# A change to a kernel

A Trainium2 kernel in raw Bass. Each change is traced through the code before it is run; then its result is given, and at the end why.

## The inputs

From the reference program:

~~~python
kernel_name = 'mk_seq_preln_d2_jaxref_r8_3e2ecb'
~~~

The reference program's inputs, by name, type and shape:

~~~text
L0_attn_inputs: float32 [4, 512, 128]
L0_attn_A: float32 [128]
L0_attn_BC: float32 [128, 128]
L0_ffn_wqkv: float32 [2, 128, 1536]
L0_ffn_q_scale: float32 [2, 64]
L0_ffn_k_scale: float32 [2, 64]
L0_ffn_wo: float32 [2, 512, 128]
L0_ffn_ln_g: float32 [2, 128]
L0_ffn_ln_b: float32 [2, 128]
L0_ffn_w1: float32 [2, 128, 682]
L0_ffn_b1: float32 [2, 682]
L0_ffn_w2: float32 [2, 341, 128]
L0_ffn_b2: float32 [2, 128]
L1_attn_Wq: float32 [128, 128]
L1_attn_bq: float32 [128]
L1_attn_Wk: float32 [128, 128]
L1_attn_bk: float32 [128]
L1_attn_Wv: float32 [128, 1024]
L1_attn_bv: float32 [1024]
L1_attn_gamma: float32 [128]
L1_attn_beta: float32 [128]
L1_ffn_gate_w: float32 [128, 32]
L1_ffn_shared_gate_w: float32 [128, 256]
L1_ffn_shared_up_w: float32 [128, 256]
L1_ffn_shared_down_w: float32 [256, 128]
L1_ffn_routed_gate_w: float32 [32, 128, 256]
L1_ffn_routed_up_w: float32 [32, 128, 256]
L1_ffn_routed_down_w: float32 [32, 256, 128]
~~~

## The kernel

This version passes the check below. Parts that the changes do not touch are left out, as marked.

~~~python
import concourse.bass as bass
from concourse import mybir
from contextlib import ExitStack
FP = mybir.dt.float32
BF = mybir.dt.bfloat16
I32 = mybir.dt.int32
U32 = mybir.dt.uint32
ALU = mybir.AluOpType
ACT = mybir.ActivationFunctionType
AX = mybir.AxisListType
P = 128
BATCH, SEQ = 4, 512
TOK = BATCH * SEQ
NT = SEQ // P
TILES = TOK // P
# ... lines 16 to 22 left out
HID, HC = 341, 3
HW = -(-HID // HC)
VW = DH + 1
H1, DK = 8, 16
GRP = 8
VG = P // GRP
PARTS = 6
RUNS = ((0, 0, 0, 3), (3, 0, 1, 2), (5, 0, 2, 1))
LEAD = 22
KS = PARTS * DK
NSH = 3
EXP, INTER = 32, 256
IC = INTER // P
SLOT_TILES = TILES + EXP - 1
# ... lines 37 to 43 stand in the diff
def after(it, per_pair, n):
    return it * per_pair + max(n, 0) + 1
COUNTED = {
    "DVE": ("ln_stats", "ln_mv", "ln_out", "scanned", "x1", "hT_hi", "ssq", "root", "normed", "rot_a", "rotated", "smax", "diffed", "o_rec",
            "o_norm", "y_att", "hs_top", "acted", "y_out"),
    "Pool": ("ln_eps", "ln_rstd", "ssq_c", "newton", "rnormed", "rot_bb", "based_y", "based"),
    "ACT": ("hT_lo", "squared", "length", "v_sb", "qkT_sb", "exped", "oT_sb", "hnT_sb", "gelued"),
    "PE": ("xnT_mm", "bc_mm", "yT_mm", "qk_mm", "v_mm", "qkT_mm", "s_mm", "pT_mm", "o_mm", "oT_mm", "wo_mm", "hnT_mm",
           "up_mm", "down_mm"),
}
def build(nc, A, out):
    with ExitStack() as ctx:
        def sb(name, shape, dt=FP):
            return ctx.enter_context(nc.sbuf_tensor(name, shape, dt))
# ... lines 58 to 62 left out
        region_r = sb("region_r", [P, 2 * 4096])
        used = {}
        def part(region, width, dt=FP):
# ... lines 66 to 69 left out
        KZW = WIN + SEQ
        kz = [part(region_a, HP * 2 * KZW).rearrange("p (h z t) -> p h z t", h=HP, z=2) for _ in range(2)]
        v_al = [part(region_a, NT * HEADS * VW).rearrange("p (t h d) -> p t h d", t=NT, h=HEADS) for _ in range(2)]
        sq = part(region_a, 2 * INNER)
        hnT = [part(region_a, SEQ), sq[:, 0:SEQ]]
        ZEROS = 4 * ROW
        zeros = part(region_a, ZEROS)
        wqkv = [part(region_d, 3 * INNER) for _ in range(LAYERS)]
        wo = [part(region_d, 4 * P).rearrange("p (c n) -> p c n", c=4) for _ in range(LAYERS)]
        w1 = [part(region_d, 2 * HC * HW).rearrange("p (g c n) -> p g c n", g=2, c=HC) for _ in range(LAYERS)]
        w2 = [part(region_d, HC * P).rearrange("p (c n) -> p c n", c=HC) for _ in range(LAYERS)]
        tab_c, tab_s = (part(region_d, LAYERS * NT * 2 * DH).rearrange("p (l t z d) -> p l t z d", l=LAYERS, t=NT, z=2)
                        for _ in range(2))
        qT = [part(region_b, HP * SEQ).rearrange("p (h t) -> p h t", h=HP) for _ in range(2)]
        v_off = [part(region_b, NT * HEADS * VW).rearrange("p (t h d) -> p t h d", t=NT, h=HEADS) for _ in range(2)]
        sdiff = [part(region_b, HEADS * P).rearrange("p (h k) -> p h k", h=HEADS) for _ in range(2)]
# ... lines 86 to 90 left out
        xr = sb("xr", [P, TILES, P])
        y = [sb(f"y{s}", [P, NT, P]) for s in range(2)]
        hT = [sb(f"hT{s}", [P, SEQ]) for s in range(2)]
# ... lines 94 to 98 left out
        ybase = rot_b[:, 0:SEQ].rearrange("p (t c) -> p t c", t=NT)
        gel = rot_b[0:HW, SEQ:2 * SEQ]
        ident = sb("ident", [P, P])
        ident_b = sb("ident_b", [P, P], BF)
        mask_b = sb("mask_b", [P, 2, P], BF)
# ... lines 104 to 117 left out
        length = part(region_a, 2 * HEADS)
        root = part(region_a, 2 * HEADS)
        newton = part(region_a, 2 * HEADS)
# ... lines 121 to 123 left out
        def stack(region, at):
            return region[:, at:at + H1 * SEQ // 2].bitcast(BF).rearrange("p (h t) -> p h t", h=H1)
        half_st = H1 * SEQ // 2
        qst = [stack(region_b, 0), stack(region_b, half_st), stack(region_r, 0)]
        kst = [stack(region_b, 2 * half_st), stack(region_b, 3 * half_st), stack(region_r, half_st)]
        pt = [region_r[:, 4096 + i * 2048:4096 + (i + 1) * 2048].rearrange("p (h t) -> p h t", h=4) for i in range(2)]
        qk_parts = [region_b[:, 4 * half_st + i * 768:4 * half_st + (i + 1) * 768].bitcast(BF)
                    .rearrange("p (r t) -> p r t", r=3) for i in range(2)]
        wq, wk, wvg, bvg = (part(region_a, P) for _ in range(4))
        wv_raw, bv_raw = region_r[:, 2048:3072], region_r[:, 3072:4096]
        z1, xn1 = y[0], hT[0]
        qk_f = [pts[0][:, i * 4:(i + 1) * 4, :].rearrange("p h q -> p (h q)") for i in range(2)]
        v1 = [pts[1][:, :, :].rearrange("p h q -> p (h q)").rearrange("p (t h g) -> p t h g", t=NT, h=H1),
              rot_b[:, :].rearrange("p (t h g) -> p t h g", t=NT, h=H1),
              region_a[:, V1_AT:V1_AT + 1024].rearrange("p (t h g) -> p t h g", t=NT, h=H1)]
        at_sb = [oT[i][:, :, :].rearrange("p c t -> p (c t)") for i in range(2)]
# ... lines 140 to 145 stand in the diff
        mneg = [sb(f"mneg{i}", [P, H1 * NT]) for i in range(2)]
        shift_r = hT[1][0:H1 * NT, 0:P]
        shift_p = hT[1][0:H1 * NT, P:P + NSH * P // 2].bitcast(BF).rearrange("p (r t) -> p r t", r=NSH)
        arec = sb("arec", [P, 2, 16])
        def part_of(z, r):
            return qk_parts[z][:, 2 - r if z else r, :]
        parts_dram = nc.dram_tensor("parts_dram", (2, 3, P, SEQ), BF).ap()
        wgu = region_a[:, :].rearrange("p (e n) -> p e n", e=EXP)
        wd = region_d[:, 0:EXP * IC * P].rearrange("p (e c n) -> p e c n", e=EXP, c=IC)
        rows_m = region_b[:, half_st:half_st + TILES * ROW].rearrange("p (t c) -> p t c", t=TILES)
        h_m = rows_m[:, :, 0:P]
        hT_m = region_b[:, 3 * half_st:4 * half_st]
        sg, su = region_r[:, 0:256], region_r[:, 256:512]
        sd = region_r[:, 512:768].rearrange("p (c n) -> p c n", c=IC)
        consts, tri_f = region_r[:, 768:896 + TILES], region_r[:, 896 + TILES:1024 + TILES]
        tri = region_r[:, 1040:1104].bitcast(BF)
        ones_b = region_r[:, 1104:1168].bitcast(BF)
        slot_id = region_r[:, 1168:1168 + AHEAD].bitcast(U32)
        hot = region_r[:, 1184:1440].bitcast(BF).rearrange("p (t e) -> p t e", t=TILES)
        silu_s = qk_f
        act_s = [region_b[:, at:at + 1024].rearrange("p (c t) -> p c t", c=IC) for at in (5120, 9344)]
        y_g = region_b[:, 0:2048].rearrange("p (t c) -> p t c", t=TILES)
        m1, m2 = region_r[:, 2048:2560], region_r[:, 2560:3072]
        m3 = region_r[0:1, 3072:3072 + (LOOP_TILES + AHEAD) * EXP]
        rows_in = [pts[1][:, :, :].rearrange("p h q -> p (h q)")[:, i * ROW:(i + 1) * ROW] for i in range(AHEAD)]
        xs_in_sb = [rows_in[i][:, 0:P] for i in range(AHEAD)]
        xsT = [region_r[:, 5632 + i * P:5632 + (i + 1) * P] for i in range(2)]
        silu_r = [region_r[:, 5888 + i * INTER:5888 + (i + 1) * INTER] for i in range(2)]
        act_r = [region_r[:, 6400 + i * INTER:6400 + (i + 1) * INTER] for i in range(2)]
        actT = [region_r[:, 6912 + i * INTER:6912 + (i + 1) * INTER] for i in range(2)]
        ys = [region_r[:, 7424 + i * P:7424 + (i + 1) * P] for i in range(AHEAD)]
        rmax, rev2, esc, score, slot_f = (region_b[:, 8608 + i * TILES:8608 + (i + 1) * TILES] for i in range(5))
        slot_i = region_b[:, 8688:8704].bitcast(U32)
        ntile, incl, base_e = (region_b[:, 8704 + i * EXP:8704 + (i + 1) * EXP] for i in range(3))
# ... lines 180 to 186 stand in the diff
        mask_f = region_r[:, 2048:2048 + 2 * P].rearrange("p (m k) -> p m k", m=2)
        ps = ctx.enter_context(nc.psum_tensor("ps", [P, 8 * BANK], FP))
        def bank(n, width=BANK, of=1):
            return ps[:, n * BANK:n * BANK + width * of]
        S = {n: sem(n) for n in (
            "x_in", "small_in", "w_in", "tabs", "idn", "zero_p", "masks",
            "ln_turn", "norm_turn", "v_turn", "ln_stats", "ln_mv", "ln_eps", "ln_rstd", "ln_out",
            "xnT_mm", "scanned", "bc_mm", "x1", "y_in", "yT_mm", "hT_lo", "hT_hi",
            "qk_mm", "v_mm", "squared", "ssq", "ssq_c", "length", "root", "newton", "rnormed", "normed", "rot_a", "rot_bb", "rotated",
            "v_sb", "qkT_mm", "qkT_sb", "s_mm", "smax", "diffed", "pT_mm", "exped", "o_mm",
            "o_rec", "o_norm", "oT_mm", "oT_sb", "wo_mm", "y_att", "hs_top", "based_y", "based", "hnT_mm", "hnT_sb",
            "up_mm", "gelued", "acted", "down_mm", "y_out", "stored")}
# ... lines 199 to 205 stand in the diff
        M = {n: sem("moe_" + n) for n in (
            "zeros", "zeroed", "w_gu", "w_d", "w_in", "w_gate", "lg_used", "tri", "hT_mm", "hT_sb", "logits", "step", "rmax", "esc", "hot",
            "rank_mm", "slots", "scaled", "up_mm", "silu", "acted", "down_mm", "x4s", "scattered",
            "sp_turn", "pool_turn", "ids", "xT_mm", "xT_sb", "gu_mm", "r_silu", "r_act", "actT_mm", "actT_sb", "y_mm", "y_sb", "x4")}
        xs_in = [sem(f"moe_xs_in{i}") for i in range(AHEAD)]
        gathered = [sem(f"moe_gathered{i}") for i in range(BATCH)]
        ys_out = [sem(f"moe_ys_out{i}") for i in range(AHEAD)]
        block = ctx.enter_context(nc.Block())
        def experts(engine, step):
            for r in range(AHEAD):
                step(0, r, False)
            with engine.Fori(1, PASSES - 1) as i:
                for r in range(AHEAD):
                    step(i, r, False)
            for r in range(AHEAD):
                step(PASSES - 1, r, True)
        def l1_steps():
            n = BATCH * 16
            for what, b in (("stat", 0), ("pre", 0), ("stat", 1), ("qk", 0), ("sums", 0), ("val", 0), ("pre", 1),
                            ("split", 0), ("load", 0), ("stat", 2), ("qk", 1), ("val", 1), ("split", 1), ("load", 1),
                            ("pre", 2)):
                yield what, b, 0
            early = {1: ("qk", 2), 3: ("val", 2), 4: ("split", 2), 5: ("load", 2), 6: ("stat", 3), 8: ("pre", 3),
                     10: ("qk", 3), 12: ("split", 3)}
# ... lines 230 to 257 left out
        for what, b, i in l1_steps():
# ... lines 259 to 272 left out
        def xr_tiles(it, s):
            return xr[:, bass.ds(it * (2 * NT) + s * NT, NT), :]
        @block.sync
        def _(sp):
# ... lines 277 to 283 left out
            for l in range(LAYERS):
                sp.dma_start(wqkv[l], A["wqkv"][l, :, :]).then_inc(S["w_in"], 16)
                sp.dma_start(wo[l], A["wo"][l, :, :].rearrange("(c p) n -> p c n", p=P)).then_inc(S["w_in"], 16)
                sp.dma_start(w1[l], A["w1"][l, :, :, :, :]).then_inc(S["w_in"], 16)
                sp.dma_start(w2[l][0:HW], A["w2"][l, :, :, :].rearrange("c p n -> p c n")).then_inc(S["w_in"], 16)
            for dst, src in ((wq, A["wq"]), (wk, A["wk"]), (gb1[:, :], A["gb1"]), (bqk[:, :], A["bqk"]),
                             (sel[:, :, :], A["sel"])):
                sp.dma_start(dst, src).then_inc(T["w_in"], 16)
            sp.wait_ge(M["zeros"], 1)
            n_z = SLOT_ROWS // P * ROW // ZEROS
            sp.dma_start(xs_dram.rearrange("(p r) c -> p (r c)", p=P).rearrange("p (n z) -> p n z", z=ZEROS),
                         zeros.unsqueeze(1).to_broadcast([P, n_z, ZEROS])).then_inc(M["zeroed"], 16)
            with sp.Fori(0, PAIRS) as it:
                for l in range(LAYERS):
                    for s in range(2):
                        sp.wait_ge(S["v_sb"], after(it, NUT, ut(l, s, 3) + 1))
                        sp.sem_inc(S["v_turn"], 1)
                        sp.wait_ge(S["o_mm"], after(it, NUT, ut(l, s, 3) + 1 - 2 * NT))
                        sp.dma_start(v_off[s][0:WIN, 1:NT], v_al[s][WIN:P, 0:NT - 1]).then_inc(v_off_in[s], 16)
                        sp.dma_start(v_off[s][WIN:P, :], v_al[s][0:WIN, :]).then_inc(v_off_in[s], 16)
                    for s in range(2):
                        sp.wait_ge(S["y_att"], after(it, NU, unit(l, s) + 1))
                        h = P // 2
                        sp.dma_start(hs[s][1:P, :, h:P], y[s][0:P - 1, :, h:P]).then_inc(hs_in[s], 16)
                        sp.dma_start(hs[s][0:1, 1:NT, h:P], y[s][P - 1:P, 0:NT - 1, h:P]).then_inc(hs_in[s], 16)
# ... lines 309 to 314 stand in the diff
            chunks = gu_chunks[:14] + [("down", 8 * c) for c in range(4)] + gu_chunks[14:]
            for what, b, i in l1_steps():
                k, g = b % 3, 16 * b + i
                if what == "probs" and g % 3 == 1 and chunks:
                    kind, e0 = chunks.pop(0)
                    sp.wait_ge(T["ex"], g)
                    if (kind, e0) == ("gu", 28):
                        sp.wait_ge(T["pv"], 8 * (BATCH - 1))
                        sp.wait_ge(T["v_sb"], BATCH)
                    if kind == "gu":
                        sp.dma_start(wgu[:, e0:e0 + 2, :], A["wgu"][:, e0:e0 + 2, :]).then_inc(M["w_gu"], 16)
                    else:
                        sp.dma_start(wd[:, e0:e0 + 8, :, :], A["wd"][:, e0:e0 + 8, :, :]).then_inc(M["w_d"], 16)
                if what == "probs" and g == 49:
                    sp.wait_ge(T["f_mm"], 48)
                    for dst, src in ((consts, A["consts"]), (tri_f, A["tri"]), (sg, A["sg"]), (su, A["su"]),
                                     (sd, A["sd"].rearrange("(c p) n -> p c n", p=P))):
# ... lines 332 to 337 stand in the diff
                    for z in range(2):
                        sp.wait_ge(T["parts"], 2 * b + z + 1)
                        sp.dma_start(parts_dram[z, :, :, :].rearrange("r p t -> p r t"), qk_parts[z]).then_inc(T["stored"], 16)
                if what == "load":
                    sp.wait_ge(T["stored"], 32 * (b + 1))
                    if b >= 3:
                        sp.wait_ge(T["f_mm"], 16 * (b - 2))
                    for row, at_q, at_k, n in RUNS:
                        for z, (st, at) in enumerate(((qst, at_q), (kst, at_k))):
                            sp.dma_start(st[k][row * DK:(row + n) * DK, :, :],
                                         parts_dram[z, at:at + n, :, :].rearrange("r (d h) t -> (r d) h t", h=H1))\
                              .then_inc(st_in[k], 16)
                if what == "shift":
                    sp.wait_ge(T["ms_sb"], b + 1)
                    for j in range(NSH):
                        sp.dma_start(qst[k][KS + j:KS + j + 1, :, :].rearrange("p h (q t) -> p (h q) t", q=NT),
                                     shift_p[:, j, :]).then_inc(sh_in[k], 16)
# ... lines 355 to 385 stand in the diff
            g = nc.gpsimd
            for name in COUNTED["Pool"]:
                pool.sem_inc(S[name], 1)
            g.memset(zeros, 0.0).then_inc(M["zeros"], 1)
            g.memset(ident[:, :], 0.0).then_inc(S["idn"], 1)
            pool.wait_ge(S["idn"], 1)
            g.affine_select(out=ident[:, :], in_=ident[:, :], compare_op=ALU.not_equal, fill=1.0,
                            base=0, pattern=[[-1, P]], channel_multiplier=1).then_inc(S["idn"], 1)
            g.memset(eps[:, :], EPS)
            g.memset(neg_half[:, :], -0.5).then_inc(S["idn"], 1)
            pool.wait_ge(S["idn"], 3)
            for s in range(2):
                g.memset(kz[s].rearrange("p h z t -> p (h z t)"), 0.0).then_inc(S["zero_p"], 1)
                g.memset(v_off[s].rearrange("p t h d -> p (t h d)"), 0.0).then_inc(S["zero_p"], 1)
                g.memset(v_al[s][:, :, :, DH:VW], 1.0).then_inc(S["zero_p"], 1)
            with pool.Fori(0, PAIRS) as it:
# ... lines 402 to 410 left out
                for l in range(LAYERS):
                    def clamp(u):
                        n = UT * l + u
                        pool.wait_ge(S["ssq"], after(it, NUT, n + 1))
                        pool.sem_inc(S["norm_turn"], 1)
                        g.tensor_scalar(ssum_c[:, :], ssum[:, :], 1e-24, None, ALU.max).then_inc(S["ssq_c"], 1)
                    def refine(u):
# ... lines 418 to 423 left out
                        pool.sem_inc(S["norm_turn"], 1)
# ... lines 425 to 427 left out
                    def rotate_half(u, half):
# ... lines 429 to 431 left out
                        tab = tab_s[:, l, t, :, half * 32:half * 32 + 32].unsqueeze(2).to_broadcast([P, 2, HEADS, 32])
# ... lines 433 to 435 left out
                    for u in range(UT):
                        n = UT * l + u
                        pool.wait_ge(S["normed"], after(it, NUT, n + 1))
                        pool.sem_inc(S["norm_turn"], 1)
# ... lines 440 to 446 left out
                    for s in range(2):
# ... lines 448 to 450 left out
                        bb = b2[:, l, :].unsqueeze(1).to_broadcast([P, NT, P])
# ... lines 452 to 454 left out
                            pool.wait_ge(S["based_y"], after(it, 2, s + 1))
                            last = g.tensor_tensor(ybase[:, :, :], ybase[:, :, :], xr_tiles(it, s), ALU.add)
                        last.then_inc(S["based"], 1)
            pool.wait_ge(S["y_out"], after(PAIRS, NU, 0))
            for what, b, i in l1_steps():
                if what == "stat":
                    n = b
                    pool.wait_ge(S["ln_mv"], after(PAIRS, NLN, n + 1))
                    g.tensor_tensor(var_eps[:, 0:NT], mv[:, :, 1], eps[:, 0:NT], ALU.add).then_inc(T["vv"], 1)
                    pool.wait_ge(T["vv"], 2 * b + 1)
                    g.tensor_tensor(var_eps[:, 0:NT], var_eps[:, 0:NT], eps[:, 0:NT], ALU.mult).then_inc(T["vv"], 1)
                    pool.wait_ge(T["vv"], 2 * b + 2)
                    g.tensor_tensor(var_eps[:, 0:NT], var_eps[:, 0:NT], mv[:, :, 1], ALU.add).then_inc(S["ln_eps"], 1)
# ... lines 468 to 473 stand in the diff
                        g.memset(z_pad(v1[k]), 0.0).then_inc(T["zero"], 1)
                    pool.wait_ge(T["zero"], 3)
                    for k in range(3):
                        g.memset(v1[k][:, :, :, VG:VG + 1], 1.0).then_inc(T["zero"], 1)
                if what == "split":
                    for z in range(2):
                        pool.wait_ge(T["part"], 4 * b + z + 1)
                        g.tensor_tensor(qk_f[z], qk_f[z], part_of(z, 0), ALU.subtract).then_inc(T["rest"], 1)
# ... lines 482 to 492 stand in the diff
                    g.tensor_tensor(var_eps[:, 0:NT], mv[:, :, 1], eps[:, 0:NT], ALU.add).then_inc(S["ln_eps"], 1)
                    pool.wait_ge(S["ln_eps"], after(PAIRS, NLN, n + 1))
                    g.tensor_tensor(rstd[:, :], var_eps[:, 0:NT], neg_half[:, 0:NT], ALU.pow).then_inc(S["ln_rstd"], 1)
            pool.wait_ge(M["slots"], 1)
            pool.wait_ge(M["scaled"], BATCH)
            pool.wait_ge(M["zeroed"], 16)
            for t in range(TILES):
                g.indirect_dma_start(out=xs_dram[:, :], out_offset=bass.IndirectOffsetOnAxis(ap=slot_i[:, t:t + 1], axis=0),
                                     in_=rows_m[:, t, :], in_offset=None).then_inc(M["scattered"], 16)
# ... lines 502 to 516 stand in the diff
                pool.sem_inc(M["pool_turn"], 1)
                g.indirect_dma_start(out=y_dram[:, :],
                                     out_offset=bass.IndirectOffsetOnAxis(ap=slot_id[:, r:r + 1], axis=0),
                                     in_=ys[r], in_offset=None).then_inc(ys_out[r], 16)
            experts(pool, pool_step)
        @block.scalar
        def _(a):
            act_ = nc.scalar.activation
            for name in COUNTED["ACT"]:
                a.sem_inc(S[name], 1)
            a.wait_ge(S["small_in"], 9 * 16)
            with a.Fori(0, PAIRS) as it:
                for l in range(LAYERS):
                    def lower_half(s):
                        a.wait_ge(S["yT_mm"], after(it, NU, unit(l, s) + 1))
                        act_(hT[s][0:64, :], ps[0:64, 5 * BANK:6 * BANK], ACT.Copy).then_inc(S["hT_lo"], 1)
# ... lines 533 to 542 left out
                    for u in range(UT):
                        s, t, n = u // NT, u % NT, UT * l + u
                        a.wait_ge(S["qk_mm"], after(it, NUT, n + 1))
                        a.wait_ge(S["ssq"], after(it, NUT, n))
                        act_(sq, bank((n % 2) * 2, of=2), ACT.Square).then_inc(S["squared"], 1)
                        a.wait_ge(S["v_mm"], after(it, NUT, n + 1))
                        act_(v_al[s][:, t, :, 0:DH], bank(4).rearrange("p (h d) -> p h d", h=HEADS),
                             ACT.Copy).then_inc(S["v_sb"], 1)
# ... lines 551 to 586 left out
            a.wait_ge(T["w_in"], 5 * 16)
            a.wait_ge(T["q_bias"], 1)
            for what, b, i in l1_steps():
                if what == "pre":
                    a.wait_ge(T["xn_mm"], b + 1)
                    if b:
                        a.wait_ge(T["v_mm"], b)
                    act_(xn1[:, :], bank(l1_bank[what, b, i]), ACT.Identity, scale=gb1[:, 0:1], bias=gb1[:, 1:2])\
                        .then_inc(T["xn_sb"], 1)
                if what == "qk":
                    a.wait_ge(T["qk_mm"], b + 1)
                    if b:
                        a.wait_ge(T["parts"], 2 * b)
                        a.wait_ge(T["stored"], 32 * b)
                    for z, scale in enumerate((DK ** -0.5, 1.0)):
# ... lines 602 to 604 left out
                        last.then_inc(T["part"], 1)
                if what == "split":
                    for z in range(2):
                        a.wait_ge(T["rest"], 2 * b + z + 1)
                        act_(part_of(z, 1), qk_f[z], ACT.Copy).then_inc(T["part"], 1)
# ... lines 610 to 626 left out
                if what == "rpre":
                    a.wait_ge(M["hT_mm"], b + 1)
                    act_(hT_m[:, b * SEQ:(b + 1) * SEQ], bank(l1_bank[what, b, i]), ACT.Copy).then_inc(M["hT_sb"], 1)
            for n in range(SHARED_EARLY, BATCH * IC):
                silu(n)
            def tokens_sb(t, j):
                a.wait_ge(M["xT_mm"], j + 1)
                if not (isinstance(j, int) and j < 2):
                    a.wait_ge(M["gu_mm"], j - 1)
                act_(xsT[t % 2], bank(t % 2)[:, 0:P], ACT.Copy).then_inc(M["xT_sb"], 1)
            def gate_sb(t, j):
                a.wait_ge(M["gu_mm"], j + 1)
                if not (isinstance(j, int) and j < 2):
                    a.wait_ge(M["r_act"], j - 1)
                act_(silu_r[t % 2], bank(2 + t % 2)[:, 0:INTER], ACT.Silu).then_inc(M["r_silu"], 1)
            def back_sb(t, j):
                a.wait_ge(M["actT_mm"], j + 1)
                if not (isinstance(j, int) and j < 2):
                    a.wait_ge(M["y_mm"], j - 1)
                act_(actT[t % 2], bank(4 + t % 2)[:, 0:INTER], ACT.Copy).then_inc(M["actT_sb"], 1)
            def act_step(i, r, last):
                for lag, do in ((XT, tokens_sb), (UP, gate_sb), (BACK, back_sb)):
                    if not last or r + lag < AHEAD:
                        do(r + lag, i * AHEAD + r + lag)
            for t in range(XT):
                tokens_sb(t, t)
            for t in range(UP):
# ... lines 654 to 657 left out
        def _(v):
            d = nc.vector
            for name in COUNTED["DVE"]:
                v.sem_inc(S[name], 1)
            def norm_stats(it, n, src):
                v.sem_inc(S["ln_turn"], 1)
# ... lines 664 to 667 left out
                v.sem_inc(S["ln_turn"], 1)
# ... lines 669 to 682 left out
            for s in range(2):
                d.memset(hT[s][64:P, 0:1], 0.0)
# ... lines 685 to 687 left out
            for l in range(LAYERS):
                for z in range(2):
                    d.tensor_tensor(tab_c[:, l, :, z, :], base_c[:, :, z, :],
                                    scales[:, l, 0, z, :].unsqueeze(1).to_broadcast([P, NT, DH]), ALU.mult)
                    last = d.tensor_tensor(tab_s[:, l, :, z, :], base_s[:, :, z, :],
                                           scales[:, l, 1, z, :].unsqueeze(1).to_broadcast([P, NT, DH]), ALU.mult)
# ... lines 694 to 697 left out
            with v.Fori(0, PAIRS) as it:
                for s in range(2):
                    norm(it, ln_front(0, s), xr_tiles(it, s), y[s])
                for s in range(2):
                    v.wait_ge(S["xnT_mm"], after(it, 2, s + 1))
                    d.tensor_tensor_scan(hT_scan[s], a_col[:, 0:1].to_broadcast([P, SEQ]), bank(6 + s), 0.0,
# ... lines 704 to 710 left out
                for l in range(LAYERS):
                    def upper_half(s):
                        v.wait_ge(S["yT_mm"], after(it, NU, unit(l, s) + 1))
                        d.tensor_copy(hT[s][64:P, 1:SEQ], ps[64:P, 5 * BANK:6 * BANK - 1]).then_inc(S["hT_hi"], 1)
# ... lines 715 to 718 left out
                    def normalise(u):
# ... lines 720 to 724 left out
                        d.tensor_tensor(qn[n % 2].rearrange("p (h d) -> p h d", d=DH), qk.rearrange("p (h d) -> p h d", d=DH),
                                        rnorm[:, :].unsqueeze(2).to_broadcast([P, 2 * HEADS, DH]), ALU.mult)\
# ... lines 727 to 732 left out
                    def scale_cos(u):
# ... lines 734 to 736 left out
                        d.tensor_tensor(rot[u % HEADS_LAG].rearrange("p (z h d) -> p z h d", z=2, h=HEADS),
                                        qn[n % 2].rearrange("p (z h d) -> p z h d", z=2, h=HEADS),
                                        tab_c[:, l, t, :, :].unsqueeze(2).to_broadcast([P, 2, HEADS, DH]), ALU.mult)\
# ... lines 740 to 745 left out
                    def scores_out(u):
# ... lines 747 to 752 left out
                        d.tensor_tensor(sdiff[n % 2], sc, smx[n % 2][:, :].unsqueeze(2).to_broadcast([P, HEADS, P]),
                                        ALU.subtract).then_inc(S["diffed"], 1)
                    def o_out(u):
# ... lines 756 to 761 left out
                        d.tensor_tensor(o_sb[s][:, t, :].rearrange("p (b h d) -> p b h d", b=2, h=4), ob[:, :, :, 0:DH],
                                        orec[n % 2][:, :, :].unsqueeze(3).to_broadcast([P, 2, 4, DH]), ALU.mult)\
# ... lines 764 to 828 left out
            def choose(b, at):
# ... lines 830 to 834 left out
                if b == 0:
                    v.wait_ge(M["w_in"], 5 * 16)
                d.tensor_reduce(top, lg, AX.X, ALU.max).then_inc(M["rmax"], 1)
                v.wait_ge(M["rmax"], b + 1)
                d.tensor_tensor(te(m1[:, 0:n]), lg, top.unsqueeze(2).to_broadcast([P, NT, EXP]), ALU.is_equal)\
                 .then_inc(M["lg_used"], 1)
                v.wait_ge(M["lg_used"], b + 1)
                link(d.tensor_tensor(te(m2[:, 0:n]), te(m1[:, 0:n]),
                                     consts[:, 0:EXP].unsqueeze(1).to_broadcast([P, NT, EXP]), ALU.mult))
                link(d.tensor_reduce(rev2[:, tiles], te(m2[:, 0:n]), AX.X, ALU.max))
                d.tensor_tensor(hot[:, tiles, :], te(m2[:, 0:n]), rev2[:, tiles].unsqueeze(2).to_broadcast([P, NT, EXP]),
                                ALU.is_equal).then_inc(M["hot"], 1)
                v.wait_ge(M["hot"], b + 1)
            def scale_rows(b):
# ... lines 849 to 854 left out
                d.tensor_copy(rows_m[:, tiles, P:ROW], consts[:, P + b * NT:P + (b + 1) * NT].unsqueeze(2))
                d.tensor_tensor(h_m[:, tiles, :], h_m[:, tiles, :], sc.unsqueeze(2).to_broadcast([P, NT, P]), ALU.mult)\
# ... lines 857 to 868 left out
            v.wait_ge(T["w_in"], 5 * 16)
            d.tensor_scalar(bqk[:, 0:1], bqk[:, 0:1], DK ** -0.5, None, ALU.mult).then_inc(T["q_bias"], 1)
            for what, b, i in l1_steps():
# ... lines 872 to 876 left out
                if what == "pre":
                    if b:
                        v.wait_ge(T["xn_mm"], b)
                    norm_apply(PAIRS, b, xb, z1)
                if what == "sums":
                    v.wait_ge(T["wv_in"], 32)
                    d.tensor_reduce(wvg, wv_raw.rearrange("p (c j) -> p c j", j=GRP), AX.X, ALU.add)
                    d.tensor_reduce(bvg, bv_raw.rearrange("p (c j) -> p c j", j=GRP), AX.X, ALU.add).then_inc(T["wv"], 1)
                if what == "val":
                    v.wait_ge(T["v_mm"], b + 1)
                    v.wait_ge(T["zero"], 6)
                    if b >= 3:
                        v.wait_ge(T["pv"], 8 * (b - 2))
                    d.tensor_tensor(v1[b % 3][:, :, :, 0:VG], bank(l1_bank[what, b, i]).rearrange("p (t h g) -> p t h g", t=NT, h=H1),
                                    bvg.rearrange("p (h g) -> p h g", h=H1).unsqueeze(1).to_broadcast([P, NT, H1, VG]),
                                    ALU.add).then_inc(T["v_sb"], 1)
# ... lines 893 to 898 left out
                if what == "shift":
                    v.wait_ge(T["ms_mm"], b + 1)
                    if b:
                        v.wait_ge(sh_in[(b - 1) % 3], 16 * NSH * ((b - 1) // 3 + 1))
                    src = ps[0:H1 * NT, l1_bank[what, b, i] * BANK:l1_bank[what, b, i] * BANK + P]
# ... lines 904 to 910 left out
                if what == "end":
# ... lines 912 to 916 left out
                    d.tensor_tensor(att[:, :, :].rearrange("p t c -> p (t c)").rearrange("p (b j g) -> p b j g", b=2, j=16),
                                    o[:, :, :, 0:VG], arec[:, :, :].unsqueeze(3).to_broadcast([P, 2, 16, VG]), ALU.mult)\
# ... lines 919 to 926 left out
                if what == "rpre":
                    if b == 0:
                        v.wait_ge(T["f_mm"], 32)
                        v.wait_ge(T["xn_mm"], BATCH)
                        v.wait_ge(M["w_in"], 5 * 16)
# ... lines 932 to 943 left out
            def te(x):
                return x.rearrange("p (t e) -> p t e", t=TILES)
# ... lines 946 to 948 left out
            link(d.tensor_tensor(m1.rearrange("p (e k) -> p e k", e=EXP), cnt.unsqueeze(2).to_broadcast([P, EXP, TILES]),
                                 consts[:, EXP:EXP + TILES].unsqueeze(1).to_broadcast([P, EXP, TILES]), ALU.is_gt))
# ... lines 951 to 953 left out
            link(d.scalar_tensor_tensor(out=te(m1), in0=base_e.unsqueeze(1).to_broadcast([P, TILES, EXP]), scalar=float(P),
# ... lines 955 to 963 left out
            link(d.tensor_tensor(m3v, consts[0:1, EXP + TILES:EXP + TILES + nst].unsqueeze(2).to_broadcast([1, nst, EXP]),
                                 incl[0:1, :].unsqueeze(1).to_broadcast([1, nst, EXP]), ALU.is_ge))
            link(d.tensor_reduce(exp_of_f, m3v, AX.X, ALU.add))
            d.tensor_scalar(exp_of, exp_of_f, float(EXP - 1), None, ALU.min).then_inc(M["slots"], 1)
# ... lines 968 to 971 left out
            def gated(t, j):
                v.wait_ge(M["r_silu"], j + 1)
                if not (isinstance(j, int) and j < 2):
# ... lines 975 to 977 left out
            def dve_step(i, r, last):
                if not last or r + UP < AHEAD:
                    gated(r + UP, i * AHEAD + r + UP)
                v.wait_ge(M["y_mm"], i * AHEAD + r + 1)
                v.wait_ge(M["ids"], i * AHEAD + r + 1)
                d.tensor_copy(ys[r], bank(6 + r % 2)[:, 0:P]).then_inc(M["y_sb"], 1)
            v.sem_inc(M["y_sb"], 2)
            for t in range(UP):
# ... lines 986 to 992 left out
        def _(pe):
            mm, tr = nc.tensor.matmul, nc.tensor.transpose
            for name in COUNTED["PE"]:
                pe.sem_inc(S[name], 1)
# ... lines 997 to 999 left out
            pe.wait_ge(S["w_in"], 8 * 16)
            with pe.Fori(0, PAIRS) as it:
# ... lines 1002 to 1013 left out
                for l in range(LAYERS):
# ... lines 1015 to 1027 left out
                    def project_qkv(u):
# ... lines 1029 to 1037 left out
                        lhs = hT[s][:, t * P:(t + 1) * P]
                        mm(bank((n % 2) * 2), lhs, wqkv[l][:, 0:INNER], start=True, stop=True)
                        mm(bank((n % 2) * 2 + 1), lhs, wqkv[l][:, INNER:2 * INNER], start=True, stop=True)\
                            .then_inc(S["qk_mm"], 1)
                        pe.wait_ge(S["v_sb"], after(it, NUT, n))
                        mm(bank(4), lhs, wqkv[l][:, 2 * INNER:3 * INNER], start=True, stop=True).then_inc(S["v_mm"], 1)
# ... lines 1044 to 1054 left out
                    def scores(u):
# ... lines 1056 to 1062 left out
                        for b in range(2):
                            bk = (n % 2) * 2 + b
                            mm(bank(bk).rearrange("p (h k) -> p h k", h=4), ident_b[:, :],
                               mask_b[:, 0 if t else 1, :].unsqueeze(1).to_broadcast([P, 4, P]),
# ... lines 1067 to 1074 left out
                    def probs_T(u):
                        n = UT * l + u
                        pe.wait_ge(S["diffed"], after(it, NUT, n + 1))
                        if u == 0:
                            pe.wait_ge(S["v_sb"], after(it, NUT, UT * (l + 1)))
# ... lines 1080 to 1171 left out
            pe.wait_ge(T["w_in"], 5 * 16)
# ... lines 1173 to 1178 left out
            def values1(b, i):
                hg, kt = i // 4, i % 4
                pe.wait_ge(T["ex"], 16 * b + 2 * i + 2)
                if kt == 0:
                    if b:
                        pe.wait_ge(T["att"], b)
                    if i == 0:
                        pe.wait_ge(T["v_sb"], b + 1)
# ... lines 1187 to 1191 left out
            def shared_up(n, n0):
                c, b = n % IC, n // IC
                for z, w in enumerate((sg, su)):
                    last = mm(bank(n0 + z), w[:, c * P:(c + 1) * P], hT_m[:, b * SEQ:(b + 1) * SEQ], start=True, stop=True)
# ... lines 1196 to 1207 left out
            for what, b, i in l1_steps():
# ... lines 1209 to 1213 left out
                if what == "pre":
                    n0 = pair_of_banks(what, b, i, (T["xn_sb"], b + 1))
# ... lines 1216 to 1218 left out
                    last.then_inc(T["xn_mm"], 1)
                if what == "qk":
                    n0 = pair_of_banks(what, b, i, (T["part"], 4 * b + 2))
                    pe.wait_ge(T["xn_sb"], b + 1)
                    mm(bank(n0), wq, xn1[:, :], start=True, stop=True)
                    mm(bank(n0 + 1), wk, xn1[:, :], start=True, stop=True).then_inc(T["qk_mm"], 1)
                if what == "val":
                    n0 = pair_of_banks(what, b, i, (T["v_sb"], b + 1))
                    pe.wait_ge(T["wv"], 1)
                    for t in range(NT):
                        last = mm(bank(n0)[:, t * P:(t + 1) * P], xn1[:, t * P:(t + 1) * P], wvg, start=True, stop=True)
                    last.then_inc(T["v_mm"], 1)
                if what == "max":
                    n0 = pair_of_banks(what, b, i, (T["mx"], 16 * b + i + 1))
                    if i == 0:
                        pe.wait_ge(st_in[k], 16 * 2 * len(RUNS) * (b // 3 + 1))
                    h = i // 2
                    for j in range(2):
                        q0 = ((i % 2) * 2 + j) * P
                        last = mm(bank(n0 + j), qst[k][0:KS, h, q0:q0 + P], kst[k][0:KS, h, :], start=True, stop=True)
                    last.then_inc(T["d_mm"], 1)
                if what == "shift":
                    n0 = pair_of_banks(what, b, i, (T["ms_sb"], b + 1))
                    pe.wait_ge(T["mx"], 16 * (b + 1))
                    tr(ps[0:H1 * NT, n0 * BANK:n0 * BANK + P], mneg[b % 2][:, :], ident[:, :]).then_inc(T["ms_mm"], 1)
# ... lines 1244 to 1250 stand in the diff
                        last = mm(bank(n0 + j), kst[k][0:KS + NSH, h0 + j, kt * P:(kt + 1) * P],
                                  qst[k][0:KS + NSH, h0 + j, :], start=True, stop=True)
                    last.then_inc(T["f_mm"], 1)
                    if i % 2 == 0 and (b or i):
                        values1(*divmod(8 * b + i // 2 - 1, 8))
                if what == "rpre":
                    n0 = pair_of_banks(what, b, i, (M["hT_sb"], b + 1))
                    pe.wait_ge(S["ln_out"], after(PAIRS, NLN, BATCH + b + 1))
                    for t in range(NT):
                        last = tr(bank(n0)[:, t * P:(t + 1) * P], h_m[:, b * NT + t, :], ident[:, :])
                    last.then_inc(M["hT_mm"], 1)
                if what == "route":
                    n0 = pair_of_banks(what, b, i, (M["lg_used"], b + 1))
                    pe.wait_ge(M["w_gate"], 16)
                    pe.wait_ge(M["hT_sb"], b + 1)
                    for t in range(NT):
                        c0 = b * SEQ + t * P
# ... lines 1268 to 1283 left out
            pe.wait_ge(M["w_in"], 5 * 16)
# ... lines 1285 to 1289 left out
            for t in range(TILES - 1):
                rest = TILES - 1 - t
                mm(bank(0)[:, (t + 1) * EXP:].rearrange("p (t e) -> p t e", e=EXP), ones_b,
                   hot[:, t, :].unsqueeze(1).to_broadcast([P, rest, EXP]), start=False, stop=True,
                   skip_group_check=True)
            for t in range(TILES):
                last = mm(bank(1)[:, 0:EXP], ones_b, hot[:, t, :], start=(t == 0), stop=(t == TILES - 1))
# ... lines 1297 to 1302 left out
            def tokens_T(t, i):
                pe.wait_ge(xs_in[t % AHEAD], i * 16 + 16 * (t // AHEAD + 1))
                tr(bank(t % 2)[:, 0:P], xs_in_sb[t % AHEAD], ident[:, :]).then_inc(M["xT_mm"], 1)
            def expert_of(t, i):
                return pe.value_load(exp_of[0:1, bass.ds(i * AHEAD + t, 1)], min_val=0, max_val=EXP - 1)
            def gate_up(t, i, e):
                pe.wait_ge(M["xT_sb"], i * AHEAD + t + 1)
                mm(bank(2 + t % 2), xsT[t % 2], wgu[:, bass.ds(e, 1), :].rearrange("p a n -> p (a n)"),
# ... lines 1311 to 1316 left out
            def down(t, i, e):
                pe.wait_ge(M["actT_sb"], i * AHEAD + t + 1)
                pe.wait_ge(M["y_sb"], i * AHEAD + t + 1)
                for c in range(IC):
                    last = mm(bank(6 + t % 2)[:, 0:P], actT[t % 2][:, c * P:(c + 1) * P],
                              wd[:, bass.ds(e, 1), c, :].rearrange("p a n -> p (a n)"), start=(c == 0), stop=(c == IC - 1))
                last.then_inc(M["y_mm"], 1)
            def pe_step(i, r, last):
                if not last or r + UP < AHEAD:
                    gate_up(r + UP, i, expert_of(r + UP, i))
                if not last or r + XT < AHEAD:
                    tokens_T(r + XT, i)
                if not last or r + BACK < AHEAD:
                    gated_T(r + BACK, i)
# ... lines 1331 to 1342 left out
def rotary_tables(np):
    f = np.float32
    half = np.arange(0, DH, 2, dtype=f)
    inv = (f(1.0) / np.power(f(10000.0), half / f(DH))).astype(f)
    t = np.arange(SEQ, dtype=f)
    fr = t[:, None] * inv[None, :]
    fr = np.concatenate([fr, fr], -1)
    base = (half + f(0.4 * DH)) / f(1.4 * DH)
    power = (t - SEQ // 2) / f(WIN // 2)
    sc = np.power(base[None, :], power[:, None]).astype(f)
    sc = np.concatenate([sc, sc], -1)
    cos, sin = np.cos(fr), np.sin(fr)
    sin = sin * np.concatenate([-np.ones(DH // 2, f), np.ones(DH // 2, f)])
    c = np.stack([cos * sc * f(8.0), cos / sc], 1)
    s = np.stack([sin * sc * f(8.0), sin / sc], 1)
    def lay(x):
        return np.ascontiguousarray(x.reshape(NT, P, 2, DH).transpose(1, 0, 2, 3).astype(f))
# ... lines 1360 to 1366 stand in the diff
    for par in range(2):
        for j in range(2):
            for g in range(VG + 1):
                sel[32 * (2 * j + par) + g, par, j, g] = 1.0
    return sel.reshape(P, 2, 2 * (VG + 1))
def arrays_of(np, i):
    def c(a):
        return np.ascontiguousarray(a)
    def by_dim(a):
        a = np.asarray(a)
        return c(a.reshape(a.shape[:-1] + (H1, DK)).swapaxes(-1, -2).reshape(a.shape))
    tab_c, tab_s = rotary_tables(np)
    q = np.arange(P)[:, None] % WIN
    k = np.arange(P)[None, :]
    inside = (q <= k) & (k <= q + WIN)
    first = inside & ~((np.arange(P)[:, None] < WIN) & (k < WIN))
# ... lines 1383 to 1392 left out
    return {
        "x": c(np.asarray(i["L0_attn_inputs"]).reshape(TOK, P)),
# ... lines 1395 to 1400 left out
        "wq": by_dim(i["L1_attn_Wq"]), "wk": by_dim(i["L1_attn_Wk"]), "wv": c(i["L1_attn_Wv"]), "bv": c(i["L1_attn_bv"]),
# ... lines 1402 to 1410 left out
        "tri": c(np.triu(np.ones((P, P), np.float32), 1)),
        "ln_gb": c(np.stack([np.asarray(i["L0_ffn_ln_g"]), np.asarray(i["L0_ffn_ln_b"])], 1).transpose(2, 0, 1)),
    }
def kernel(**inputs):
# ... lines 1415 to 1420 left out
    args = {n: nc.dram_tensor(f"in_{n}", a.shape, _mybir.dt.from_np(a.dtype), kind="ExternalInput").ap()
            for n, a in arrays.items()}
    out = nc.dram_tensor("out_0", (TOK, P), _mybir.dt.float32, kind="ExternalOutput").ap()
    build(nc, args, out)
    r = _run(nc, [{f"in_{n}": a for n, a in arrays.items()}], core_ids=[0])
    return r.results[0]["out_0"].reshape(BATCH, SEQ, P)
~~~

## The check

Each version is built for the chip and then run in the instruction-level simulator with its race detector on. The run must end, and the outputs must be finite and agree with the reference within bounds. A version can fail by a data race, a semaphore race, a deadlock, NaN or inf, wrong values, a read of memory that it has not written, or a refusal by the build. The simulator fills memory that was never written with NaN and refuses most reads of bytes that still belong to an earlier tile. The race detector takes semaphore waits and drains, with what follows from them, as order. Queue order serves between TensorE's matmuls and transposes, except in the row-tile case below; on another engine it does not order a compute instruction's write after an earlier compute instruction's read, whatever the distance. It also counts as data races, when nothing orders them, two engines on one PSUM bank and 32-partition quadrant, reads included; two matmuls from different row tiles of one tiling mode into one bank and quadrant; and two Pool instructions in which different Q7 cores both read or both write the same 16 partitions, the cores being counted from each operand's start partition. A wait on an engine's compute instruction covers its earlier compute instructions. Most reads of SBUF or PSUM bytes last written under another tensor's name are refused, padding included.

## Change 1, to the kernel above

~~~diff
--- before.py
+++ after.py
@@ -37,7 +37,7 @@
 AHEAD = 4
 LOOP_TILES = -(-SLOT_TILES // AHEAD) * AHEAD
 PASSES = LOOP_TILES // AHEAD
-UP, XT, BACK = 2, 3, 1
+UP, XT, BACK, NUM = 2, 3, 1, 2
 SLOT_ROWS = (LOOP_TILES + AHEAD) * P
 ROW = P + 1
 NEG = -1e30
@@ -140,6 +140,7 @@
         att = y[1]
         ones_f = sb("ones_f", [P, EXP])
         sel = sb("sel", [P, 2, 2 * (VG + 1)])
+        ones_row = hT[1][0:NSH, 320:320 + P // 2].bitcast(BF)
         gate_w = hT[1][:, 384:384 + EXP]
         gb1 = sb("gb1", [P, 2])
         bqk = sb("bqk", [P, 2])
@@ -180,7 +181,7 @@
         exp_of_f = region_b[0:1, 8800:8800 + LOOP_TILES + AHEAD]
         exp_of = region_b[0:1, 8864:8864 + LOOP_TILES + AHEAD].bitcast(I32)
         xs_dram = nc.dram_tensor("xs_dram", (SLOT_ROWS, ROW), FP).ap()
-        y_dram = nc.dram_tensor("y_dram", (1 + TOK, P), FP).ap()
+        y_dram = nc.dram_tensor("y_dram", (AHEAD + TOK, P), FP).ap()
         base_c = region_r[:, 0:NT * 2 * DH].rearrange("p (t z d) -> p t z d", t=NT, z=2)
         base_s = region_r[:, 512:1024].rearrange("p (t z d) -> p t z d", t=NT, z=2)
         scales = region_r[:, 1024:1024 + LAYERS * 4 * DH].rearrange("p (l c z d) -> p l c z d", l=LAYERS, c=2, z=2)
@@ -199,7 +200,7 @@
         v_off_in = [sem(f"v_off_in{s}") for s in range(2)]
         hs_in = [sem(f"hs_in{s}") for s in range(2)]
         T = {n: sem("l1_" + n) for n in (
-            "w_in", "wv_in", "wv", "q_bias", "vv", "zero", "ones", "xn_mm", "xn_sb", "qk_mm", "qk_sb", "v_mm", "v_sb", "part", "rest", "parts", "stored",
+            "w_in", "wv_in", "wv", "q_bias", "vv", "ones_row", "zero", "ones", "xn_mm", "xn_sb", "qk_mm", "qk_sb", "v_mm", "v_sb", "part", "rest", "parts", "stored",
             "d_mm", "mx", "ms_mm", "ms_part", "ms_sb", "f_mm", "ex", "pv", "at_sb", "sel_mm", "rec", "att", "x3")}
         st_in = [sem(f"l1_st_in{i}") for i in range(3)]
         sh_in = [sem(f"l1_sh_in{i}") for i in range(3)]
@@ -309,6 +310,12 @@
             sp.wait_ge(S["y_out"], after(PAIRS, NU, 0))
             sp.dma_start(wv_raw, A["wv"]).then_inc(T["wv_in"], 16)
             sp.dma_start(bv_raw, A["bv"].partition_broadcast(P)).then_inc(T["wv_in"], 16)
+            def ones_under(k):
+                rows = kst[k][KS:KS + NSH, :, :].rearrange("p h (n t) -> p (h n) t", t=P)
+                sp.dma_start(rows, ones_row.unsqueeze(1).to_broadcast([NSH, H1 * NT, P])).then_inc(T["ones"], 16)
+            sp.wait_ge(T["ones_row"], 1)
+            ones_under(0)
+            ones_under(1)
             sp.dma_start(gate_w, A["gate"]).then_inc(M["w_gate"], 16)
             sp.wait_ge(M["zeroed"], 16)
             gu_chunks = [("gu", 2 * c) for c in range(EXP // 2)]
@@ -332,6 +339,7 @@
                         sp.dma_start(dst, src).then_inc(M["w_in"], 16)
                 if what == "load" and b == 2:
                     sp.wait_ge(T["wv"], 1)
+                    ones_under(2)
                 if what == "split":
                     if b:
                         sp.wait_ge(st_in[(b - 1) % 3], 16 * 2 * len(RUNS) * ((b - 1) // 3 + 1))
@@ -355,31 +363,31 @@
             sp.wait_ge(M["scattered"], 16 * TILES)
             for r in range(AHEAD):
                 sp.dma_start(rows_in[r], xs_dram[r * P:(r + 1) * P, :]).then_inc(xs_in[r], 16)
-            for t in range(XT):
-                sp.wait_ge(M["xT_mm"], t + 1)
-                sp.wait_ge(M["ids"], t + 1)
-                sp.dma_start(rows_in[t], xs_dram[(t + AHEAD) * P:(t + AHEAD + 1) * P, :]).then_inc(xs_in[t], 16)
+            def refill(t, j):
+                sp.wait_ge(M["xT_mm"], j + 1)
+                if not isinstance(j, int):
+                    sp.sem_inc(M["sp_turn"], 1)
+                sp.wait_ge(M["ids"], j + 1)
+                if not isinstance(j, int):
+                    sp.sem_inc(M["sp_turn"], 1)
+                sp.dma_start(rows_in[t], xs_dram[bass.ds((j + AHEAD) * P, P), :]).then_inc(xs_in[t], 16)
             def sp_step(i, r, last):
                 if not last:
-                    sp.wait_ge(M["xT_mm"], i * AHEAD + r + XT + 1)
-                    sp.sem_inc(M["sp_turn"], 1)
-                    sp.wait_ge(M["ids"], i * AHEAD + r + XT + 1)
-                    sp.sem_inc(M["sp_turn"], 1)
-                    t = (r + XT) % AHEAD
-                    row = (i * AHEAD + r + XT + AHEAD) * P
-                    sp.dma_start(rows_in[t], xs_dram[bass.ds(row, P), :]).then_inc(xs_in[t], 16)
+                    refill((r + NUM) % AHEAD, i * AHEAD + r + NUM)
+            for t in range(NUM):
+                refill(t, t)
             experts(sp, sp_step)
             for r in range(AHEAD):
                 sp.wait_ge(ys_out[r], 16 * PASSES)
             for b in range(BATCH):
-                rows = y_dram[1 + b * SEQ:1 + (b + 1) * SEQ, :].rearrange("(t p) c -> p t c", p=P)
+                rows = y_dram[AHEAD + b * SEQ:AHEAD + (b + 1) * SEQ, :].rearrange("(t p) c -> p t c", p=P)
                 sp.dma_start(y_g[:, b * NT:(b + 1) * NT, :], rows).then_inc(gathered[b], 16)
             for b in range(BATCH):
                 sp.wait_ge(M["x4"], b + 1)
                 rows = out[b * SEQ:(b + 1) * SEQ, :].rearrange("(t p) c -> p t c", p=P)
                 sp.dma_start(rows, xr[:, b * NT:(b + 1) * NT, :]).then_inc(S["stored"], 16)
             for r in range(AHEAD):
-                sp.wait_ge(xs_in[r], 16 * (PASSES + (r < XT)))
+                sp.wait_ge(xs_in[r], 16 * (PASSES + (r < NUM)))
             sp.wait_ge(S["stored"], 16 * BATCH)
         @block.gpsimd
         def _(pool):
@@ -468,6 +476,7 @@
                     pool.wait_ge(S["ln_eps"], after(PAIRS, NLN, n + 1))
                     g.tensor_tensor(rstd[:, :], var_eps[:, 0:NT], neg_half[:, 0:NT], ALU.pow).then_inc(S["ln_rstd"], 1)
                 if (what, b) == ("stat", 0):
+                    g.memset(ones_row, 1.0).then_inc(T["ones_row"], 1)
                     for k in range(3):
                         if k == 2:
                             pool.wait_ge(M["zeroed"], 16)
@@ -482,11 +491,6 @@
                     for z in range(2):
                         pool.wait_ge(T["part"], 4 * b + z + 3)
                         g.tensor_tensor(part_of(z, 2), qk_f[z], part_of(z, 1), ALU.subtract).then_inc(T["parts"], 1)
-                if what == "split" and b == 2:
-                    pool.wait_ge(T["parts"], 2 * (b + 1))
-                    for k in range(3):
-                        g.memset(kst[k][KS:KS + NSH, :, :], 1.0).then_inc(T["ones"], 1)
-                        pool.wait_ge(T["ones"], k + 1)
                 if what == "rstat":
                     n = BATCH + b
                     pool.wait_ge(S["ln_mv"], after(PAIRS, NLN, n + 1))
@@ -502,15 +506,16 @@
             def number(t, i):
                 pool.wait_ge(xs_in[t % AHEAD], i * 16 + 16 * (t // AHEAD + 1))
                 pool.sem_inc(M["pool_turn"], 1)
-                g.tensor_copy(slot_id[:, t % AHEAD:t % AHEAD + 1], rows_in[t % AHEAD][:, P:ROW]).then_inc(M["ids"], 1)
-            for t in range(XT):
+                g.tensor_scalar(slot_id[:, t % AHEAD:t % AHEAD + 1], rows_in[t % AHEAD][:, P:ROW], float(t % AHEAD), None,
+                                ALU.max).then_inc(M["ids"], 1)
+            for t in range(NUM):
                 number(t, 0)
             def pool_step(i, r, last):
-                if r or not isinstance(i, int) or i:
-                    pool.wait_ge(ys_out[(r - 1) % AHEAD], i * 16 + 16 * (r > 0))
+                if r >= 2 or not isinstance(i, int) or i:
+                    pool.wait_ge(ys_out[(r - 2) % AHEAD], i * 16 + 16 * (r >= 2))
                     pool.sem_inc(M["pool_turn"], 1)
-                if not last or r + XT < AHEAD:
-                    number(r + XT, i)
+                if not last or r + NUM < AHEAD:
+                    number(r + NUM, i)
                 pool.wait_ge(M["ids"], i * AHEAD + r + 1)
                 pool.sem_inc(M["pool_turn"], 1)
                 pool.wait_ge(M["y_sb"], i * AHEAD + r + 3)
@@ -1244,7 +1249,7 @@
                 if what == "probs":
                     n0 = pair_of_banks(what, b, i, (T["ex"], 16 * b + i + 1))
                     if i == 0:
-                        pe.wait_ge(T["ones"], min(b, 2) + 1)
+                        pe.wait_ge(T["ones"], 16 * 3)
                         pe.wait_ge(sh_in[k], 16 * NSH * (b // 3 + 1))
                     kt, h0 = (i % 8) // 2, 4 * (i // 8) + 2 * (i % 2)
                     for j in range(2):
@@ -1360,7 +1365,7 @@
     return lay(c), lay(s)
 def routing_constants(np):
     row = np.concatenate([EXP - np.arange(EXP), P * np.arange(TILES), np.arange(P - EXP - TILES)])
-    ids = 1 + P * np.arange(TILES)[None, :] + np.arange(P)[:, None]
+    ids = AHEAD + P * np.arange(TILES)[None, :] + np.arange(P)[:, None]
     return np.concatenate([np.broadcast_to(row, (P, P)), ids], 1).astype(np.float32)
 def selector(np):
     sel = np.zeros((P, 2, 2, VG + 1), np.float32)
~~~

### Trace

1. The hunks in order:
   - `NUM = 2` is added beside `UP, XT, BACK`.
   - `ones_row` is a bf16 view of `hT[1]`, partitions 0..2, columns 320..383.
   - `y_dram` grows from 1+TOK to AHEAD+TOK rows.
   - Semaphore `T["ones_row"]` is added.
   - SP gets `ones_under(k)`, which writes `kst[k]` rows KS..KS+2. It is called for k=0,1 after the first loop and for k=2 at `("load", 2)`.
   - SP `refill` replaces the row reload, with lag NUM in place of XT. The gather base and the final `xs_in` count change with it.
   - Pool gains a memset of `ones_row` and loses its three `kst` memsets.
   - Pool `number` becomes a `tensor_scalar` max, and the `ys_out` wait moves from one scatter back to two.
   - PE waits `T["ones"]` for 48.
   - Token ids start at AHEAD.

2. Does `ones_row` overlap a neighbour? `shift_r` is columns 0..127. `shift_p` is 128 to 128+3·64 = 320, exclusive. `ones_row` is 320..383, which bitcasts to 128 bf16, and `gate_w` starts at 384. All are disjoint. The earlier uses of `hT[1]` as matmul operand are in the first loop, and Pool passes `pool.wait_ge(S["y_out"], after(PAIRS, NU, 0))` before the memset. The last `y_out` depends on those matmuls. Closed.

3. Is the copy legal and are its bytes written first? H1=8 and SEQ=512, so `p h (n t) -> p (h n) t` with t=128 gives [3, 32, 128]. The h step of 512 is four n steps of 128, so the merge is regular. H1*NT is 32, matching the broadcast source. Partitions come from dim 0 on both sides, a source may repeat, and both are bf16, so no cast is asked of SP's queue. The descriptors are 96 runs of 256 bytes. `sp.wait_ge(T["ones_row"], 1)` follows the memset that increments it. Closed.

4. Can that wait stall? Pool reaches the memset at `("stat", 0)` after `ln_mv`, `vv` and `ln_eps`. Those need DVE's statistics, which need `T["w_in"]`, whose DMAs SP issues before its first loop. DVE needs `wv_in` only at "sums", and those two DMAs are issued before the new wait. No cycle.

5. What do `kst[0]` and `kst[1]` lie on? half_st is 2048, so they are `region_b` columns 4096..8191, under the old `v_off` area. That area's readers end before `y_out`, which SP has waited for. The L1 loads write rows `row * DK` up to 96, since RUNS reach 6·16 = 96 = KS, so rows 96..98 stay untouched. "max" reads `0:KS` only, so it cannot race the ones. `part_of` storage starts at 8192. `rows_m` reaches column 4111, and its tile 15 belongs to batch 3, after the batch-3 probabilities.

6. `kst[2]` is `region_r` columns 2048..4095, exactly `wv_raw` and `bv_raw`. DVE reduces both and increments `T["wv"]` on the second, and a wait on the later instruction covers the earlier one. The order `sp.wait_ge(T["wv"], 1)` then `ones_under(2)` therefore puts the write after the reads. Closed.

7. Does PE's wait for 48 before `probs(0, 0)` deadlock on the copy at `("load", 2)`? Lines 230 to 257, which place the `early` steps, are left out. The version before gives a bound: there PE waited `ones` ≥ 1 at the same place, and Pool raised it after `split 2`, which needs PE's `qk 2`. That version ran, so PE's `qk 2` (key 1) comes before `probs(0, 0)`. All 16 "max" steps also precede it, through `T["mx"]` in "shift". Keys 1 to 12 thus fall in the 16 "max" steps of batch 0, and key 5, `load 2`, precedes the probabilities as well. SP's waits there are `stored` ≥ 96 and `wv`, neither of which depends on probabilities.

8. Could the shared semaphore be met early? Three DMAs give 48 in all, and the only printed wait is for 48. The Trainium skill's DMA page warns that intermediate counts of a shared semaphore mean nothing, but the full total needs every increment. Batch 3 reuses `kst[0]`, whose ones persist. The removed Pool wait on `parts` loses nothing printed: ACT's "qk" waits `T["parts"]` ≥ 2b before it rewrites `qk_f`.

9. Refill, with j the tile number: SLOT_TILES is 47, LOOP_TILES 48, PASSES 12. The prologue j=0,1 loads tiles 4,5. Step (0,0) is j=2, tile 6, slot 2. A middle step (5,1) is j=23, slot 3, tile 27. The last, (10,3), is j=45, slot 1, tile 49, inside 52 tiles. Slots 0 and 1 get 13 loads and slots 2 and 3 get 12, which matches `PASSES + (r < NUM)`. PE's last token tile is 47, loaded by j=43. `bass.ds` with a plain integer was already used in pass 0. The waits `xT_mm` ≥ j+1 and `ids` ≥ j+1 cover both readers of `rows_in[j % 4]`, and only one load per `xs_in` semaphore is open at a time.

10. Scatter n: Pool at step n waits for scatter n−2. For (0,2) that is `ys_out[0]` ≥ 16. For (5,0) it is `ys_out[2]` ≥ 80, the fifth one. For (11,3) it is `ys_out[1]` ≥ 192. Then `number(n+2)` rewrites slot (n+2)%4 of `slot_id`, which is the slot of scatter n−2, just completed. Closed.

11. Does DVE still overwrite `ys[n % 4]` safely? It waits `ids` ≥ n+1, so `number(n)` has run. That is issued at Pool step n−2, after its wait for scatter n−4, the previous reader of this buffer. The new lag and the new wait shift together and the cover is exact.

12. Two scatters can now be in flight. Do they hit one row of `y_dram`? Real ids are 4 and up, and the max with 0..3 leaves them unchanged. A padding row has id 0, since `xs_dram` is zeroed, and becomes r, its slot. Scatters n−1 and n have different r; scatter n−4, with the same r, is complete. Duplicates inside one DMA fall only in dump rows 0..3; here their copies are all alike, since the padding rows of `xs_dram` are zero and a tile's rows go through one expert, and the gather from AHEAD onward never reads them, so it does not matter which copy lands there. Routing names each token once, as step 13 uses.

13. The gather reads `AHEAD + b * SEQ`, and the ids are AHEAD + 128t + p, so rows agree and all 2048 are written. The ids are exact in fp32. `tensor_scalar` with max is already issued on Pool for `ssum_c`; here the operands are SBUF, with a uint32 output as in the earlier copy.

14. A cycle in the expert loop? PE step n wants tile n+3, from refill n−1, which wants `ids` ≥ n. Pool raises that at step n−3, after issuing scatter n−4 and waiting for n−5. Those need PE and DVE steps no later than n−4, so every dependency points backward. The prologue's tiles 0..3 come from the initial loads.

15. No fault is found. The riskiest accesses are the two overlapping scatters, closed by `float(t % AHEAD)` with the wait on `ys_out[(r - 2) % AHEAD]`, and PE's wait for 48, closed by the ordering argument in step 7, which rests partly on left-out lines. The forecast is a pass.

Verdict before the run: it passes the check (chance of passing: 88 in 100).

### Result

The version passed the check.

## Why change 1 passed

A near version failed with a data race:

~~~text
RaceCondition: Single-core race (core 0)
WRITE(region_r) without proper synchronization with prior op WRITE(region_r) that updates l1_wv_in to 32, but this WRITE only waited on l1_wv_in >= 0. Both are SDMA packets (numbered per (queue, engine) ring, over the whole run, in the order their producers registered them): prior is packets on HWDGE queue of SP (qSPDynamicHW) engines 0,1,2,3,4,5,6,7,8,9,10,11,12,13,14,15 (#57 on engine 0); current is packets on HWDGE queue of SP (qSPDynamicHW) engines 0,1,2 (#60 on engine 0): the two DMAs spray these bytes over their engines differently (or the simulator does not know which engine moves which [cut]
[cut]
~~~

From that version to this one:

~~~diff
--- before.py
+++ after.py
@@ -311,8 +311,10 @@
             sp.dma_start(wv_raw, A["wv"]).then_inc(T["wv_in"], 16)
             sp.dma_start(bv_raw, A["bv"].partition_broadcast(P)).then_inc(T["wv_in"], 16)
-            sp.wait_ge(T["ones_row"], 1)
-            for k in range(3):
+            def ones_under(k):
                 rows = kst[k][KS:KS + NSH, :, :].rearrange("p h (n t) -> p (h n) t", t=P)
                 sp.dma_start(rows, ones_row.unsqueeze(1).to_broadcast([NSH, H1 * NT, P])).then_inc(T["ones"], 16)
+            sp.wait_ge(T["ones_row"], 1)
+            ones_under(0)
+            ones_under(1)
             sp.dma_start(gate_w, A["gate"]).then_inc(M["w_gate"], 16)
             sp.wait_ge(M["zeroed"], 16)
@@ -338,4 +340,5 @@
                 if what == "load" and b == 2:
                     sp.wait_ge(T["wv"], 1)
+                    ones_under(2)
                 if what == "split":
                     if b:
~~~

The place most easily broken is the ones copy into `kst[2]`. `kst[2]` is `stack(region_r, half_st)`, `region_r` columns 2048 to 4095, and `wv_raw, bv_raw = region_r[:, 2048:3072], region_r[:, 3072:4096]` cover the same columns on all partitions, the three ones rows included. SP loads both by DMA just before.

In this version `ones_under(2)` stands directly after `sp.wait_ge(T["wv"], 1)`. DVE raises `T["wv"]` on its second reduce, after `v.wait_ge(T["wv_in"], 32)`. So both loads have landed and both reduces have finished before the new write.

The near version ran `for k in range(3)` right after `sp.wait_ge(T["ones_row"], 1)`, which says nothing about `wv_in`. The message reports a write of `region_r` against the prior write that brings `l1_wv_in` to 32, while the later one "only waited on l1_wv_in >= 0". Both are on SP's queue. The later one uses engines 0,1,2, which fits the three-row destination. The rule, stated in the Trainium skill's DMA page, is that one queue does not order a DMA's write after an earlier DMA's write to the same bytes; a wait on the earlier one's completion semaphore does.

`ones_under(0)` and `ones_under(1)` may stay early, because those stacks lie in `region_b`.

On a chip. No chip run of this version is shown, and a pass in the simulator leaves that open.

The trace in hindsight. Step 6 decided it: it names the overlap of `kst[2]` with `wv_raw` and `bv_raw` and closes it by the wait on `T["wv"]`. The near version's run confirms that this wait carries the order.



Step 7 rested partly on the left-out lines of `l1_steps`, inferring from the earlier PE wait that `load 2` precedes the first probabilities; the pass settles that no deadlock arises there. Step 5's claim about `rows_m` and batch 3 also leans on unprinted step order. The pass settles the two-scatter doubt of step 12 for the simulator only.

To carry over. When a DMA is added whose destination aliases a buffer loaded by an earlier DMA on the same queue, look for a wait that covers that load's completion and its last reader on a compute engine, since the queue gives neither.
